# A change to a kernel

A Trainium2 kernel in raw Bass. Each change is traced through the code before it is run; then its result is given, and at the end why.

## The inputs

From the reference program:

~~~python
kernel_name = 'mk_decoder_postln_d1_seqx_r4_6f8ad3'
~~~

The reference program's inputs, by name, type and shape:

~~~text
x: float32 [1, 2048, 256]
ctx_1024: float32 [1, 1601, 256]
mask_Bx1x1xS2_bf1: bool [1, 1, 1, 1601]
L0_attn_qkv_w: float32 [768, 256]
L0_attn_proj_w: float32 [256, 256]
L0_attn_proj_b: float32 [256]
L0_attn_slopes: float32 [16]
L0_xattn_Wq: float32 [256, 256]
L0_xattn_Wk: float32 [256, 256]
L0_xattn_Wv: float32 [256, 256]
L0_xattn_Wo: float32 [256, 256]
L0_ffn_router_w: float32 [8, 256]
L0_ffn_w1: float32 [8, 1024, 256]
L0_ffn_b1: float32 [8, 1024]
L0_ffn_w2: float32 [8, 256, 1024]
L0_ffn_b2: float32 [8, 256]
~~~

## The kernel

This version passes the check below. Parts that the changes do not touch are left out, as marked.

~~~python
from contextlib import ExitStack
import concourse.bass as bass
from concourse import mybir
import numpy as np
ALU = mybir.AluOpType
ACT = mybir.ActivationFunctionType
AX = mybir.AxisListType
F32 = mybir.dt.float32
F32R = mybir.dt.float32r
BF16 = mybir.dt.bfloat16
U8 = mybir.dt.uint8
I32 = mybir.dt.int32
P = 128
N = 2048
C = 256
CT = C // P
H = 16
D = C // H
NX = 1601
NXP = -(-NX // P) * P
TT = N // P
QB = 512
NQB = N // QB
E = 8
F = 1024
FT = F // P
SB = 128
# ... lines 28 to 30 left out
NBLK = NSLOT // P
# ... lines 32 to 35 left out
WBUF = 3
ROWS = N + P
XSLOTS = 4
# ... lines 39 to 42 left out
HL = 2
BIAS_ROWS = 4
PAIR_ROWS = 3 * D
M_ROWS = BIAS_ROWS + PAIR_ROWS
S_ROWS = M_ROWS + HL
HALF = N // 2
SUM_AT = 2
LEAD = 5
RING = 3
PRING = 12
# ... lines 53 to 55 left out
TABLE = N - P + HALF
XCH = 402
MASKED = -1.0e38
SCALE = float(D) ** -0.5
# ... lines 60 to 65 stand in the diff
        self.nk = nk
        self.single = single
        self.beats = 1 if single else 2
# ... lines 69 to 75 left out
        self.nm = (4 if single else 2) * TT
        self.prologue = self.fills(0, self.nm, 1) + [("shift", 0, 0, 1, None)] + self.fills(0, self.first(LEAD), 2)
    def first(self, slot):
        return self.nm * slot // self.nb
    def fills(self, first, end, ahead, swap=0):
# ... lines 81 to 102 left out
        items = []
        slot = b + LEAD
# ... lines 105 to 128 left out
        before = h - 1
        items = self.head_items(before if isinstance(before, int) else 1)
        at = [i[0] for i in items].index("shift")
# ... lines 132 to 135 left out
        before = h - 1
        items = self.head_items(before if isinstance(before, int) else 1)
        at = [i[0] == "max" and i[3] == 1 for i in items]
# ... lines 139 to 141 left out
def layer(nc, x, xT, ctxT, mask, wqkvT, wrotT, wpT, bp, slopes, xwqT, xwkT, xwvT, xwoT, rT, w1T, b1T, w2T, b2,
          cosT, sinT, constQ, constQX, constKL, constK0, ones3, ident, identb, dist, distT, sel, pick, out):
    with ExitStack() as ctx:
        def sb(name, shape, dt=F32):
            return ctx.enter_context(nc.sbuf_tensor(name, shape, dt))
# ... lines 147 to 150 left out
        X = sb("X", [P, TT, C])
        AT = sb("AT", [P, TT, C])
        XT = sb("XT", [P, CT, N])
# ... lines 154 to 164 left out
        persistent, sb = sb, lambda name, shape, dt=F32: attention_memory.enter_context(nc.sbuf_tensor(name, shape, dt))
        attention_memory = ExitStack()
        VAf = sb("VA", [P, TT * C])
        VA = VAf[:, :].rearrange("p (t c) -> p t c", c=C)
        CXf = sb("CX", [P, CT * NXP])
        CX = CXf[:, :].rearrange("p (k n) -> p k n", k=CT)
        wset = sb("wset", [P, CT * 7 * C])
        wqkv, wrot, xwk, xwv = (wset[:, CT * a * C:CT * b * C].rearrange("p (k c) -> p k c", k=CT)
# ... lines 173 to 176 left out
        VX = sb("VX", [P, NXP // P, C])
        oper = sb("oper", [P, RING * (HALF + N)], F32R)
        QO = oper[:, 0:RING * HALF].rearrange("p (r n) -> p r n", r=RING)
        KO = oper[:, RING * HALF:].rearrange("p (r n) -> p r n", r=RING)
        VS = sb("VS", [P, RING, TT, 2 * D])
        parts = sb("parts", [P, 3, HL, QB], F32R)
        flatX = X[:, :, :].rearrange("p t c -> p (t c)")
        cosS = flatX[:, 0:N]
        sinS = flatX[:, N:2 * N]
        late = sb("late", [P, PRING - XRING, QB])
        flatXT = XT[:, :, :].rearrange("p k n -> p (k n)")
        PT = [flatXT[:, i * QB:(i + 1) * QB] for i in range(XRING)] + [late[:, i, :] for i in range(PRING - XRING)]
        QF = late[:, 0:3, :]
        ATT = late[:, :, :].rearrange("p (b k) n -> p b k n", b=2)
# ... lines 191 to 198 stand in the diff
        table0 = flatAT[:, 0:TABLE]
        OS = sb("OS", [P, QB])
        xwq = sb("xwq", [P, CT, C])
        bpS = sb("bpS", [P, C])
        idb = sb("idb", [P, P], BF16)
        dTS = sb("dTS", [P, P], BF16)
        slB = sb("slB", [P, H])
# ... lines 206 to 217 stand in the diff
        SHW = sb("SHW", [P, P])
        MT = sb("MT", [HL * TT, P], F32R)
        RC = sb("RC", [P, 4, 4, 1])
        pickS = sb("pickS", [6 * H, 3])
        attention_memory.close()
        sb = persistent
        W2R = sb("W2R", [P, E * PER])
        W1 = sb("W1", [P, WBUF, CT, F])
        HID = sb("HID", [P, 2, FT, SB])
        XS = sb("XS", [P, XSLOTS, HB2, C])
# ... lines 228 to 238 left out
        first = sb("first", [P, 2, TT])
# ... lines 240 to 245 left out
        same = sb("same", [P, E])
# ... lines 247 to 273 left out
        OL = flatXT[:, 0:TT * P].bitcast(BF16).rearrange("p (n s) -> p n s", s=P)
        OH = flatXT[:, TT * P:TT * P + TT * NBLK].bitcast(BF16).rearrange("p (n b) -> p n b", b=NBLK)
        OV = flatAT[:, 0:2 * TT * NBLK].bitcast(BF16).rearrange("p (n v b) -> p n v b", v=2, b=NBLK)
        OG = flatAT[:, 2 * TT * NBLK:5 * TT * NBLK].bitcast(BF16).rearrange("p (n v b) -> p n v b", v=3, b=NBLK)
# ... lines 278 to 288 left out
        B = [banks[:, i * QB:(i + 1) * QB] for i in range(8)]
        S = B[0:SBANKS]
        R = [banks[:, (SBANKS + 2 * i) * QB:(SBANKS + 2 * i + 2) * QB] for i in range(RSLOTS)]
        R1 = B[SBANKS:SBANKS + 2 * RSLOTS]
        OA = B[7]
# ... lines 294 to 304 left out
        s_c = sem("context_loaded")
# ... lines 306 to 308 left out
        s_xb = sem("stream_bias_added")
        s_clear = sem("operands_cleared")
# ... lines 311 to 313 left out
        s_rope = sem("rope_tables_loaded")
        s_m = sem("misc_constants_loaded")
        s_zero = sem("buffers_cleared")
        s_prep = sem("proj_ready")
        s_prepfree = sem("proj_read")
        s_chain = sem("slope_chain")
        s_q = sem("prep_value_ready")
        s_hi = sem("prep_high_ready")
        s_lo = sem("prep_parts_ready")
        s_st = [sem(f"parts_stored{i}") for i in range(3)]
        s_v = sem("v_proj_ready")
        s_vs = sem("v_proj_saved")
        s_sl = sem("slope_rows_ready")
# ... lines 327 to 330 left out
        s_const = sem("constant_rows_placed")
# ... lines 332 to 385 left out
        class Att:
            def __init__(self, name):
# ... lines 388 to 397 left out
                self.table = sem(f"{name}_bias_table_ready")
                self.zeroed = sem(f"{name}_bias_columns_zeroed")
                self.biased = sem(f"{name}_diagonal_biased")
                self.chain = sem(f"{name}_shift_chain")
                self.cols = sem(f"{name}_shift_cols_ready")
        SA, XA = Att("self"), Att("cross")
# ... lines 404 to 413 stand in the diff
        @block.sync
        def _(sp):
            sp.dma_start(XT[:, :, :], xT.rearrange("(k p) n -> p k n", p=P)).then_inc(s_x, 16)
            sp.dma_start(wqkv[:, :, :], wqkvT.rearrange("(k p) n -> p k n", p=P)).then_inc(s_w, 16)
            sp.dma_start(wrot[:, :, :], wrotT.rearrange("(k p) n -> p k n", p=P)).then_inc(s_w, 16)
            sp.dma_start(cosS, cosT).then_inc(s_rope, 16)
            sp.dma_start(sinS, sinT).then_inc(s_rope, 16)
            sp.dma_start(CX[:, :, 0:NX], ctxT.rearrange("(k p) n -> p k n", p=P)).then_inc(s_c, 16)
# ... lines 422 to 426 left out
            def store_parts(items, first):
                for n, (kind, half, c0, w) in enumerate(items):
                    i = first + n
                    sp.wait_ge(s_lo, i + 1)
                    sp.dma_start(dest[kind][:, half * P:(half + 1) * P, c0:c0 + w].rearrange("s r c -> r s c"),
                                 parts[:, i % 3, :, 0:w].bitcast(F32)).then_inc(s_st[i % 3], 16)
            def stored(count):
                for i in range(3):
                    sp.wait_ge(s_st[i], 16 * ((count - i + 2) // 3))
            sp.wait_ge(s_sl, 1)
# ... lines 437 to 445 stand in the diff
                def load_queries(h, c):
                    head = bass.ds(h * D, D)
                    ld = A.loaded[c]
                    for g in range(2):
                        q = QF32[64 * g + BIAS_ROWS:64 * g + M_ROWS, c, :]
                        cols = slice(g * HALF, (g + 1) * HALF)
                        sp.dma_start(q[0:2 * D, :], qsrc[0:2, head, cols]).then_inc(ld, 16)
                        sp.dma_start(q[2 * D:3 * D, :], qsrc[0, head, cols]).then_inc(ld, 16)
                def load_keys(h, c):
                    head = bass.ds(h * D, D)
                    ld = A.loaded[c]
                    for g in range(2):
                        k = KF32[64 * g + BIAS_ROWS:64 * g + M_ROWS, c, 0:plan.nk * P]
                        sp.dma_start(k[0:2 * D, :], ksrc[0:1, head, :].to_broadcast([2, D, plan.nk * P])).then_inc(ld, 16)
                        sp.dma_start(k[2 * D:3 * D, :], ksrc[1, head, :]).then_inc(ld, 16)
                        if alibi:
                            sp.dma_start(KF32[64 * g + 1:64 * g + BIAS_ROWS:2, c, :],
                                         slD[bass.ds(h * 6, 6), :][0:4:2, :]).then_inc(ld, 16)
                def place_shift(h, c):
                    if alibi:
                        sp.wait_ge(A.freed, plan.max_end(h))
                        for g in range(2):
                            cols = slice(g * HALF, (g + 1) * HALF)
                            q = QF32[64 * g:64 * g + BIAS_ROWS, c, :]
                            sp.dma_start(q[0:BIAS_ROWS:2, :], slD[bass.ds(h * 6, 6), cols][0:4:2, :]).then_inc(A.shift_loaded, 16)
                            sp.dma_start(q[1:BIAS_ROWS:2, :], negD[:, cols].to_broadcast([2, HALF])).then_inc(A.shift_loaded, 16)
                    sp.wait_ge(A.freed, plan.shift_end(h))
                    for g in range(2):
                        for s in range(HL):
# ... lines 475 to 497 stand in the diff
                        load_queries(h, h)
                    store_parts(PREP2[4:], NPREP + 4)
                    stored(NPREP + len(PREP2))
# ... lines 501 to 564 left out
        def _(pool):
# ... lines 566 to 576 left out
            pool.memset(VS[:, :, :, D:2 * D], 0.0).then_inc(s_zero, 1)
            pool.memset(zeros[:, :], 0.0)
            pool.wait_ge(s_zero, 2)
            pool.memset(VS[:, :, :, D:D + 1], 1.0).then_inc(s_zero, 1)
            pool.iota(base[:, :], pattern=[[1, TABLE]], base=P - N, channel_multiplier=-1,
                      allow_small_or_imprecise_dtypes=True).then_inc(s_base, 1)
            pool.wait_ge(s_base, 1)
            pool.tensor_scalar(base[:, :], base[:, :], 0.0, None, ALU.min).then_inc(s_base, 1)
            pool.wait_ge(s_base, 2)
# ... lines 586 to 592 stand in the diff
                alibi = A is SA
                cuts = [TABLE * i // 8 for i in range(9)]
                def stage(h, c):
                    if alibi:
                        pool.tensor_tensor(DB[:, c, :], dTS[:, :], sl8[:, bass.ds(h, 1)].to_broadcast([P, P]), ALU.mult)
                    pool.tensor_copy(VS[:, c, 0:nk, 0:D], V[:, 0:nk, bass.ds(h * D, D)]).then_inc(A.v, 1)
                def table(h, c, piece):
                    lo, hi = cuts[piece], cuts[piece + 1]
                    dst = table0 if isinstance(h, int) and h == 0 else tables[c]
                    pool.tensor_tensor(dst[:, lo:hi], base[:, lo:hi], sl8[:, bass.ds(h, 1)].to_broadcast([P, hi - lo]),
                                       ALU.mult).then_inc(A.table, 1)
                def step(h, c, turn):
                    whole = isinstance(h, int)
                    ahead = not (whole and (h == 0 or h + 2 >= H))
# ... lines 607 to 612 left out
                    for kt in range(nk):
                        if kt == 0:
                            pool.wait_ge(A.shift_loaded, (h + 1) * 16 * 8)
                        else:
                            at = 4 * (kt - 1) + plan.order(kt - 1).index(kt // 4)
                            pool.wait_ge(A.scores, plan.nu * h + (at + 1))
                        pool.sem_inc(s_cue, 1)
# ... lines 620 to 625 stand in the diff
                            stage(h + 2, (c + 2) % RING)
                            pool.wait_ge(A.v, h + 3)
                            pool.wait_ge(A.freed, plan.ring_before(h))
                        elif ahead and 2 <= kt <= 9:
                            pool.sem_inc(s_cue, 1)
                            table(h + 2, (c + 2) % RING, kt - 2)
                            pool.wait_ge(A.table, 8 * h + (15 + kt))
# ... lines 633 to 654 stand in the diff
                head_steps(pool, step)
            pool.wait_ge(s_k, 16 * 7)
            pool.wait_ge(s_sl, 2)
            attention(SA, SELF, VA)
            pool.wait_ge(SA.scores, SELF.nu * H)
            for r in range(RING):
                for g in range(2):
                    pool.tensor_scalar(QO[64 * g:64 * g + 1, r, :], base[64 * g:64 * g + 1, 0:HALF], 0.0, 1.0,
                                       ALU.mult, ALU.add).then_inc(s_qone, 1)
# ... lines 664 to 700 left out
            for c in range(2):
                half = slice(c * TT, (c + 1) * TT)
# ... lines 703 to 713 left out
            for i in range(NTILES):
# ... lines 715 to 717 left out
                for j in range(HB2):
                    blk = i * HB2 + j
                    if blk:
                        pool.wait_ge(s_add, 16 * blk)
                    pool.wait_ge(s_ysv, blk + 1)
                    pool.indirect_dma_start(sumD[:, :], bass.IndirectOffsetOnAxis(ap=owner[:, blk:blk + 1], axis=0),
# ... lines 724 to 761 stand in the diff
                def ring_item(item, pos, bank, h, c):
                    kind, a, b, ahead, edge = item
                    slot = (R1 if plan.single else R)[bank % plan.slots]
                    if pos >= plan.slots:
                        pe.wait_ge(A.freed, pos + (1 - plan.slots))
                    if kind == "max":
                        c2 = (c + ahead) % RING
                        if edge == "first":
                            pe.wait_ge(A.loaded[c2], loads_due(h, c, ahead))
                        g = a // (TT // 2)
                        col = a % (TT // 2) * P
                        for n in range(plan.beats):
                            k0 = (plan.beats * b + n) * ch
                            mm = pe.matmul(slot[:, n * QB:n * QB + ch], QO[64 * g:64 * g + M_ROWS, c2, col:col + P],
# ... lines 776 to 820 left out
                def step(h, c, turn):
# ... lines 822 to 824 left out
                    pos = plan.ring_before(h)
# ... lines 826 to 828 left out
                    off = 0
                    for b in range(plan.nb):
# ... lines 831 to 834 left out
                        for token in plan.sequence(b):
# ... lines 836 to 842 left out
                            elif not first:
                                pv_batch(plan.nb - 1, h - 1, (c - 1) % RING, int(token[1]))
                        for beat in beats:
                            next(beat)
                pos = 0
# ... lines 848 to 854 stand in the diff
                end = plan.ring_before(H)
                for _ in ring_item(("sum", 0, 0, 0, None), end, end, H - 1, 0):
                    pass
            def project_norm(call, A, plan, w):
                pe.wait_ge(A.freed, plan.ring_before(H) + 1)
                b0 = call * NG * CT
                def turn_heads(g):
                    if g:
                        pe.wait_ge(s_att, b0 + CT * g)
                    for k in range(CT):
                        for q in range(GT4):
                            mm = pe.transpose(B[k][:, q * P:(q + 1) * P], AT[:, GT4 * g + q, k * P:(k + 1) * P], idf[:, :])
                        mm.then_inc(s_tr, 1)
                def project(g):
# ... lines 869 to 871 left out
                    for q in range(GT4):
                        for k in range(CT):
                            mm = pe.matmul(B[2 + q // 2][:, q % 2 * C:(q % 2 + 1) * C], ATT[:, g % 2, k, q * P:(q + 1) * P],
# ... lines 875 to 877 left out
                def turn_stream(g):
# ... lines 879 to 881 left out
                    for k in range(CT):
                        for q in range(GT4):
                            mm = pe.transpose(B[4 + k][:, q * P:(q + 1) * P], X[:, GT4 * g + q, k * P:(k + 1) * P], idf[:, :])
                        mm.then_inc(s_xt, 1)
                def router(g):
                    pe.wait_ge(s_xts, b0 + CT * (g + 1))
                    for t in range(GT4 * g, GT4 * (g + 1)):
                        for k in range(CT):
                            mm = pe.matmul(B[7][:, t * E:(t + 1) * E], XT[:, k, t * P:(t + 1) * P], rS[:, k, :],
# ... lines 891 to 903 left out
                if call:
                    router(NG - 3)
                    router(NG - 2)
# ... lines 907 to 920 stand in the diff
            project_norm(1, XA, CROSS, xwo)
            pe.wait_ge(s_aux, 16)
            pe.wait_ge(s_cnt, 1)
            pe.matmul(B[6][:, 0:P], held[:, :, :].rearrange("p t e -> p (t e)"), onesB[:, :], start=True, stop=True,
                      skip_group_check=True).then_inc(s_sum, 1)
            pe.matmul(B[5][:, 0:TT * E], lower[:, :], held[:, :, :].rearrange("p t e -> p (t e)"), start=True, stop=False,
# ... lines 927 to 932 left out
            for n in range(2 * TT):
# ... lines 934 to 936 left out
                mm = pe.matmul(B[0][:, 0:2 * NBLK], OL[:, n, :], OV[:, n, :, :].rearrange("p v b -> p (v b)"),
# ... lines 938 to 940 left out
            for n in range(2 * TT):
                mm = pe.matmul(B[1][:, 0:3 * NBLK], OL[:, n, :], OG[:, n, :, :].rearrange("p v b -> p (v b)"),
# ... lines 943 to 946 left out
            HB, OB, XB = B[0:4], B[4:6], B[6:8]
# ... lines 948 to 956 left out
            def first_layer(i):
# ... lines 958 to 960 left out
                for n in range(HB_TILE):
                    if i >= 2:
                        pe.wait_ge(s_gelu, (i - 2) * HB_TILE + n + 1)
                    for q in range(HEADS_OF_F):
                        f = HEADS_OF_F * n + q
                        for k in range(CT):
                            mm = pe.matmul(HB[2 * b + n][:, q * SB:(q + 1) * SB], W1[:, i % WBUF, k, f * P:(f + 1) * P],
                                           XST[:, b, k, :], start=(k == 0), stop=(k == CT - 1), skip_group_check=True)
                    mm.then_inc(s_hid, 1)
            def second_layer(i, at):
# ... lines 971 to 974 left out
                for f in range(FT):
                    mm = pe.matmul(OB[b][:, 0:C], HID[:, b, f, :], W2R[:, bass.ds(at + f * C, C)],
# ... lines 977 to 982 left out
            for i in range(NTILES):
# ... lines 984 to 986 left out
                if i:
                    second_layer(i - 1, at)
                at = expert_at(i)
# ... lines 990 to 1012 stand in the diff
                    if not (isinstance(h, int) and h == 0):
                        act.wait_ge(A.freed, plan.ring_before(h + 1))
                    act.activation(OS[:, :], OA, ACT.Copy).then_inc(A.saved, 1)
                def step(h, c, turn):
                    first = isinstance(h, int) and h == 0
# ... lines 1018 to 1033 left out
            def transposes(call):
# ... lines 1035 to 1047 left out
                for g in range(NG):
# ... lines 1049 to 1056 left out
                    for q in range(GT4):
                        act.activation(X[:, GT4 * g + q, :], X[:, GT4 * g + q, :], ACT.Identity, bias=varG[:, p, 5, q:q + 1],
                                       scale=varG[:, p, 4, q:q + 1]).then_inc(s_xn, 1)
# ... lines 1060 to 1066 stand in the diff
            act.activation(odds[:, 1, :], odds[:, 0, :], ACT.Exp).then_inc(s_ge, 1)
            def save_rows(i):
                act.wait_ge(s_xst, i + 1)
                if i >= 2:
                    act.wait_ge(s_hid, (i - 1) * HB_TILE)
                act.activation(XST[:, i % 2, :, :].rearrange("p k n -> p (k n)"), B[6 + i % 2][:, 0:CT * SB], ACT.Copy).then_inc(s_xss, 1)
            def normalize(g):
                act.wait_ge(s_nF, g + 1)
                for t in range(4 * g, 4 * g + 4):
                    act.activation(X[:, t, :], AT[:, t, :], ACT.Identity, bias=varF[:, 5, t:t + 1],
                                   scale=varF[:, 4, t:t + 1]).then_inc(s_outn, 1)
# ... lines 1078 to 1080 left out
            for i in range(NTILES):
                b = i % 2
                act.wait_ge(s_b1[b], 16 * (i // 2 + 1))
                for n in range(HB_TILE):
# ... lines 1085 to 1087 left out
                    for q in range(HEADS_OF_F):
                        f = HEADS_OF_F * n + q
                        ins = act.activation(HID[:, b, f, :], HB[2 * b + n][:, q * SB:(q + 1) * SB], ACT.Gelu,
# ... lines 1091 to 1102 left out
        def _(dve):
            links = {}
            def link(ins, s):
# ... lines 1106 to 1141 stand in the diff
            link(dve.tensor_tensor(slRowB[:, 1:2], slRow[:, 1:2], slRowB[:, 0:1].bitcast(F32), ALU.subtract), s_chain)
# ... lines 1143 to 1159 stand in the diff
                def ring_item(item, pos, bank, h, c):
                    kind, a, b, ahead, edge = item
                    slot = (R1 if plan.single else R)[bank % plan.slots]
                    x0 = b * HALF - a * P
                    biased = kind == "max" and alibi and x0 < P - 1
                    if alibi and edge == "first":
                        dve.wait_ge(A.table, 8 * h + 8 * (1 + ahead))
                    dve.wait_ge(A.filled, pos + 1)
                    if biased:
                        dve.sem_inc(s_seen, 1)
                    if kind == "max":
                        if plan.single:
                            dve.tensor_reduce(CM[:, a, b:b + 1], slot[:, 0:ch], AX.X, ALU.max).then_inc(A.freed, 1)
                        elif not alibi:
                            dve.tensor_reduce(CM[:, a, b:b + 1], slot.rearrange("p (n k) -> p n k", n=2)[:, :, 0:ch],
                                              AX.XY, ALU.max).then_inc(A.freed, 1)
                        elif not biased:
                            dve.tensor_reduce(CM[:, a, b:b + 1], slot, AX.X, ALU.max).then_inc(A.freed, 1)
# ... lines 1178 to 1184 stand in the diff
                            dve.wait_ge(A.freed, pos + 1)
                            dve.tensor_reduce(NM[:, :], CM[:, :, 0:2 * (3 - plan.beats)], AX.X, ALU.max, negate=True).then_inc(A.chain, 1)
                            dve.wait_ge(A.chain, n + 1)
                            dve.tensor_copy(SHW[:, 0:TT].bitcast(F32R), NM[:, :]).then_inc(A.chain, 1)
                            dve.wait_ge(A.chain, n + 2)
                            dve.tensor_tensor(SHW[:, TT:2 * TT].bitcast(F32R), NM[:, :], SHW[:, 0:TT], ALU.subtract).then_inc(A.cols, 1)
# ... lines 1191 to 1200 left out
                def step(h, c, turn):
                    pos, bank, off = plan.ring_before(h), plan.static_before(h, c), 0
                    for b in range(plan.nb):
                        if alibi:
                            tile = S[(c * plan.nu + 4 * b) % SBANKS][:, b % 4 * P:(b % 4 + 1) * P]
                            dve.wait_ge(A.scores, plan.nu * h + (4 * b + 1))
                            dve.tensor_tensor(tile, tile, DB[:, c, :], ALU.add).then_inc(A.biased, 1)
                        for item in plan.ring_items(b, h):
                            ring_item(item, pos + off, bank + off, h, c)
                            off += 1
# ... lines 1211 to 1216 stand in the diff
                ring_item(("sum", 0, 0, 0, None), end, end, H - 1, 0)
            def group_norms(call):
                for g in range(NG):
# ... lines 1220 to 1230 left out
                    dve.tensor_scalar(varG[:, p, 0, :], aggG[:, p, :, 1], EPS, None, ALU.add).then_inc(s_grp, 1)
                    dve.wait_ge(s_gsd, call * NG + g + 1)
                    link(dve.reciprocal(varG[:, p, 2, :], varG[:, p, 1, :]), s_ln)
                    link(dve.tensor_tensor(varG[:, p, 3, :], varG[:, p, 2, :], varG[:, p, 2, :], ALU.mult), s_ln)
                    link(dve.tensor_tensor(varG[:, p, 3, :], varG[:, p, 3, :], varG[:, p, 0, :], ALU.mult), s_ln)
                    link(dve.tensor_scalar(varG[:, p, 3, :], varG[:, p, 3, :], -0.5, 1.5, ALU.mult, ALU.add), s_ln)
                    link(dve.tensor_tensor(varG[:, p, 4, :], varG[:, p, 2, :], varG[:, p, 3, :], ALU.mult), s_ln)
# ... lines 1238 to 1246 stand in the diff
            def glink(ins):
                gc[0] += 1
                ins.then_inc(s_gc, 1)
# ... lines 1250 to 1360 left out
    pos = np.arange(N)
# ... lines 1362 to 1417 left out
~~~

## The check

Each version is built for the chip and then run in the instruction-level simulator with its race detector on. The run must end, and the outputs must be finite and agree with the reference within bounds. A version can fail by a data race, a semaphore race, a deadlock, NaN or inf, wrong values, a read of memory that it has not written, or a refusal by the build. The simulator fills memory that was never written with NaN and refuses most reads of bytes that still belong to an earlier tile. The race detector takes semaphore waits and drains, with what follows from them, as order. Queue order serves between TensorE's matmuls and transposes, except in the row-tile case below; on another engine it does not order a compute instruction's write after an earlier compute instruction's read, whatever the distance. It also counts as data races, when nothing orders them, two engines on one PSUM bank and 32-partition quadrant, reads included; two matmuls from different row tiles of one tiling mode into one bank and quadrant; and two Pool instructions in which different Q7 cores both read or both write the same 16 partitions, the cores being counted from each operand's start partition. A wait on an engine's compute instruction covers its earlier compute instructions. Most reads of SBUF or PSUM bytes last written under another tensor's name are refused, padding included.

## Change 1, to the kernel above

~~~diff
--- before.py
+++ after.py
@@ -60,6 +60,7 @@
 MAX_BIAS = 8.0
 EPS = 1e-5
 GT4 = 4
+BIASED_BESIDE = 5
 NG = TT // GT4
 class Plan:
     def __init__(self, nk, chunk, causal, single, vparts, sequences):
@@ -191,8 +192,9 @@
         scratch = late[:, 3, :]
         DB = sb("DB", [P, RING, P])
         flatAT = AT[:, :, :].rearrange("p t c -> p (t c)")
-        T1 = flatAT[:, 0:2 * QB].rearrange("p (b n) -> p b n", b=2)
-        T2 = flatAT[:, 2 * QB:4 * QB].rearrange("p (b n) -> p b n", b=2)
+        flatVX = VX[:, :, :].rearrange("p t c -> p (t c)")
+        T1 = flatVX[:, 0:2 * QB].rearrange("p (b n) -> p b n", b=2)
+        T2 = flatVX[:, 2 * QB:4 * QB].rearrange("p (b n) -> p b n", b=2)
         slopeF = flatAT[0:6 * H, 4 * QB:4 * QB + N]
         tables = [CXf[:, 0:TABLE], wset[:, 0:TABLE],
                   parts[:, :, :, :].rearrange("p a b c -> p (a b c)")[:, 0:TABLE].bitcast(F32)]
@@ -206,12 +208,10 @@
         mU8 = scratch[64:65, 0:(NX + 3) // 4].bitcast(U8)[:, 0:NX]
         posS, negS, mRow = rows[0:2, :], rows[32:33, :], rows[64:65, 0:NXP].bitcast(F32R)
         sl8 = sb("sl8", [P, H])
-        slR = scratch[:, QB - H:QB]
-        slPF = sb("slPF", [P, 3, H])
-        slP = sb("slP", [P, 3, H], BF16)
         slRow = sb("slRow", [6 * H, 8])
         slRowB = sb("slRowB", [6 * H, 4], F32R)
         skip = [sb("skip", [P, 2 * QB], BF16)[:, :], wset[:, TABLE:TABLE + QB].bitcast(BF16)]
+        skip0 = [skip[0], OS[:, :].bitcast(BF16)]
         CM = sb("CM", [P, TT, 4])
         NM = sb("NM", [P, TT])
         zeros = sb("zeros", [P, P])
@@ -404,10 +404,20 @@
         block = ctx.enter_context(nc.Block())
         def items_of(kind, n):
             return [(kind, half, c * n, n) for half in range(CT) for c in range(4)]
-        PREP1 = items_of("q", QB) + items_of("k", QB) + items_of("xk", NXP // 4)
+        ROPE = items_of("q", QB)[0:4] + items_of("k", QB)[0:4] + items_of("q", QB)[4:] + items_of("k", QB)[4:]
+        NOW, BESIDE = 8, 16
+        PREP1 = ROPE + items_of("xk", NXP // 4)
         PREP2 = items_of("xq", QB)
         dest = {"q": qD, "k": kD, "xk": kxD, "xq": qxD}
         NPREP = len(PREP1)
+        NVX = NXP // P
+        beside_rope = 2 * (BESIDE - NOW)
+        beside_keys = beside_rope + NPREP - BESIDE
+        def values_beside(n):
+            if n < beside_rope:
+                return []
+            first = (n - beside_rope) if n < beside_keys else beside_keys - beside_rope + 3 * (n - beside_keys)
+            return list(range(min(first, NVX), min(first + (1 if n < beside_keys else 3), NVX)))
         def head_steps(engine, body):
             for h in range(H):
                 body(h, h % RING, h // RING)
@@ -437,9 +447,7 @@
             sp.dma_start(slD, slopeF).then_inc(s_slout, 16)
             sp.wait_ge(s_rows, 2)
             sp.dma_start(negD, negS).then_inc(s_neg, 16)
-            store_parts(PREP1[0:16], 0)
-            sp.wait_ge(s_q, 16)
-            sp.dma_start(X[:, :, :], x.rearrange("(t p) c -> p t c", p=P)).then_inc(s_m, 16)
+            store_parts(PREP1[0:NOW], 0)
             def attention_loads(A, plan, qsrc, ksrc):
                 alibi = A is SA
                 QF32, KF32 = QO.bitcast(F32), KO.bitcast(F32)
@@ -475,23 +483,33 @@
                             t0 = s * TT + g * TT // 2
                             sp.dma_start(QF32[64 * g + M_ROWS + s:64 * g + M_ROWS + s + 1, c, :],
                                          MT[t0:t0 + TT // 2, :].bitcast(F32)).then_inc(A.shift_loaded, 16)
+                def place_positions(r):
+                    sp.wait_ge(s_clear, r + 1)
+                    for g in range(2):
+                        sp.dma_start(KF32[64 * g:64 * g + BIAS_ROWS:2, r, :],
+                                     posS).then_inc(s_const, 16)
                 if alibi:
-                    for r in range(RING):
-                        sp.wait_ge(s_clear, r + 1)
-                        for g in range(2):
-                            sp.dma_start(KF32[64 * g:64 * g + BIAS_ROWS:2, r, :],
-                                         posS).then_inc(s_const, 16)
-                    stored(16)
+                    for r in range(RING - 1):
+                        place_positions(r)
                     sp.wait_ge(s_slout, 16)
                     sp.wait_ge(s_neg, 16)
+                    sp.wait_ge(s_const, 16 * 2 * (RING - 1))
+                    stored(NOW)
+                    load_keys(0, 0)
+                    load_queries(0, 0)
+                    store_parts(PREP1[NOW:BESIDE], NOW)
+                    load_keys(1, 1)
+                    load_queries(1, 1)
+                    sp.wait_ge(s_q, BESIDE)
+                    sp.dma_start(X[:, :, :], x.rearrange("(t p) c -> p t c", p=P)).then_inc(s_m, 16)
+                    place_positions(RING - 1)
                     sp.wait_ge(s_const, 16 * 2 * RING)
-                for h in range(RING):
-                    load_keys(h, h)
-                    if alibi:
-                        load_queries(h, h)
-                if alibi:
-                    store_parts(PREP1[16:], 16)
+                    load_keys(2, 2)
+                    load_queries(2, 2)
+                    store_parts(PREP1[BESIDE:], BESIDE)
                 else:
+                    for h in range(RING):
+                        load_keys(h, h)
                     store_parts(PREP2[0:4], NPREP)
                     stored(NPREP + 4)
                     for h in range(RING):
@@ -586,7 +604,7 @@
             def clear(r):
                 pool.tensor_scalar(QO[:, r, :], base[:, 0:HALF], 0.0, None, ALU.mult)
                 pool.tensor_scalar(KO[:, r, :], base[:, 0:N], 0.0, 1.0, ALU.mult, ALU.add).then_inc(s_clear, 1)
-            for r in range(RING):
+            for r in range(RING - 1):
                 clear(r)
             def attention(A, plan, V):
                 nk = plan.nk
@@ -620,6 +638,10 @@
                         g, col = kt // 8, kt % 8 * P
                         pool.tensor_copy(QO[64 * g:64 * g + BIAS_ROWS, c, col:col + P], zeros[64 * g:64 * g + BIAS_ROWS, :]).then_inc(A.zeroed, 1)
                         pool.wait_ge(A.zeroed, TT * h + (kt + 1))
+                        if h == BIASED_BESIDE:
+                            pool.wait_ge(s_m, 16 * 4)
+                            pool.tensor_tensor(X[:, kt, :], X[:, kt, :], bpS[:, :], ALU.add).then_inc(s_xb, 1)
+                            pool.wait_ge(s_xb, kt + 1)
                         if ahead and kt == 1:
                             pool.wait_ge(A.pv, plan.nb * h)
                             pool.sem_inc(s_cue, 1)
@@ -633,22 +655,20 @@
                 if alibi:
                     pool.wait_ge(s_base, 2)
                     pool.wait_ge(s_slout, 16)
-                    pool.wait_ge(s_q, 16)
                     for piece in range(8):
                         table(0, 0, piece)
                     pool.wait_ge(s_vs, TT)
-                    stage(0, 0)
-                    pool.wait_ge(s_vs, TT + NXP // P)
+                    for h in range(RING):
+                        stage(h, h)
+                    clear(RING - 1)
+                    pool.wait_ge(s_vs, TT + NVX)
+                    for piece in range(8):
+                        table(1, 1, piece)
                     for i in range(3):
                         pool.wait_ge(s_st[i], 16 * (NPREP // 3))
-                    for h in range(1, RING):
-                        stage(h, h)
-                        for piece in range(8):
-                            table(h, h, piece)
-                    pool.wait_ge(s_m, 16 * 4)
-                    pool.tensor_tensor(X[:, :, :], X[:, :, :], bpS[:, :].unsqueeze(1).to_broadcast([P, TT, C]), ALU.add).then_inc(s_xb, 1)
+                    for piece in range(8):
+                        table(2, 2, piece)
                     pool.wait_ge(A.table, 8 * RING)
-                    pool.wait_ge(s_xb, 1)
                 else:
                     for h in range(RING):
                         stage(h, h)
@@ -724,38 +744,52 @@
                                             YS[:, i % 2, j, :], None, compute_op=ALU.add).then_inc(s_add, 16)
         @block.tensor
         def _(pe):
-            def prep(items, first):
-                for n, (kind, half, c0, w) in enumerate(items):
-                    i = first + n
-                    wt, off = {"q": (wqkv, 0), "k": (wqkv, C), "xk": (xwk, 0), "xq": (xwq, 0)}[kind]
-                    src = CX if kind == "xk" else XT
-                    if i >= 2:
+            def prep(i, part, pair):
+                kind, half, c0, w = (PREP1 + PREP2)[i]
+                wt, off = {"q": (wqkv, 0), "k": (wqkv, C), "xk": (xwk, 0), "xq": (xwq, 0)}[kind]
+                rope = kind in "qk"
+                if part == 0:
+                    if rope and i >= 2:
                         pe.wait_ge(s_prepfree, i - 1)
-                    for k in range(CT):
-                        mm = pe.matmul(B[2 * (i % 2)][:, 0:w], wt[:, k, off + half * P:off + (half + 1) * P],
-                                       src[:, k, c0:c0 + w], start=(k == 0), stop=(k == CT - 1))
-                    if kind in "qk":
-                        for k in range(CT):
-                            mm = pe.matmul(B[2 * (i % 2) + 1][:, 0:w], wrot[:, k, off + half * P:off + (half + 1) * P],
-                                           src[:, k, c0:c0 + w], start=(k == 0), stop=(k == CT - 1))
+                    elif not rope and (i >= BESIDE + 2):
+                        pe.wait_ge(s_lo, i - 1)
+                    src, wt = (CX if kind == "xk" else XT), wt
+                else:
+                    src, wt = XT, wrot
+                for k in range(CT):
+                    mm = pe.matmul(pair[part][:, 0:w], wt[:, k, off + half * P:off + (half + 1) * P],
+                                   src[:, k, c0:c0 + w], start=(k == 0), stop=(k == CT - 1))
+                if part == 1 or not rope:
                     mm.then_inc(s_prep, 1)
-            def v_proj(src, wt, off, n, first):
-                for t in range(n):
-                    i = first + t
-                    if i >= 2:
-                        pe.wait_ge(s_vs, i - 1)
-                    for k in range(CT):
-                        mm = pe.matmul(B[4 + i % 2][:, 0:C], src[:, k, t * P:(t + 1) * P], wt[:, k, off:off + C],
-                                       start=(k == 0), stop=(k == CT - 1))
-                    mm.then_inc(s_v, 1)
+            def v_proj(src, wt, off, t, i, bank):
+                for k in range(CT):
+                    mm = pe.matmul(bank[:, 0:C], src[:, k, t * P:(t + 1) * P], wt[:, k, off:off + C],
+                                   start=(k == 0), stop=(k == CT - 1))
+                mm.then_inc(s_v, 1)
             pe.wait_ge(s_x, 16)
             pe.wait_ge(s_w, 32)
-            prep(PREP1[0:16], 0)
-            v_proj(XT, wqkv, 2 * C, TT, 0)
-            pe.wait_ge(s_c, 16 * 6)
-            pe.wait_ge(s_zero, 3)
-            prep(PREP1[16:], 16)
-            v_proj(CX, xwv, 0, NXP // P, TT)
+            for i in range(NOW):
+                for part in range(2):
+                    prep(i, part, B[2 * (i % 2):2 * (i % 2) + 2])
+            for t in range(TT):
+                if t >= 2:
+                    pe.wait_ge(s_vs, t - 1)
+                v_proj(XT, wqkv, 2 * C, t, t, B[4 + t % 2])
+            def beside_maxima(n):
+                if n < beside_rope:
+                    i = NOW + n // 2
+                    prep(i, n % 2, ((B[0], B[1]), (B[2], B[7]))[i % 2])
+                elif n < beside_keys:
+                    if n == beside_rope:
+                        pe.wait_ge(s_prepfree, BESIDE)
+                        pe.wait_ge(s_c, 16 * 6)
+                        pe.wait_ge(s_zero, 3)
+                    i = BESIDE + n - beside_rope
+                    prep(i, 0, (B[2 * (i % 2)],))
+                for t in values_beside(n):
+                    if t >= 2:
+                        pe.wait_ge(s_vs, TT + t - 1)
+                    v_proj(CX, xwv, 0, t, TT + t, (B[1], B[7])[t % 2])
             def attention(A, plan):
                 alibi = A is SA
                 nk, ch = plan.nk, plan.chunk
@@ -848,7 +882,12 @@
                 for item in plan.prologue:
                     for _ in ring_item(item, pos, pos, -1, RING - 1):
                         pass
+                    if alibi and pos < plan.nm:
+                        beside_maxima(pos)
                     pos += 1
+                if alibi:
+                    pe.wait_ge(s_lo, NPREP)
+                    pe.wait_ge(s_vs, TT + NVX)
                 head_steps(pe, step)
                 for part in range(plan.vparts):
                     pv_batch(plan.nb - 1, H - 1, (H - 1) % RING, part)
@@ -907,14 +946,15 @@
                 turn_stream(NG - 1)
                 if call:
                     router(NG - 1)
-            pe.wait_ge(s_prepfree, NPREP)
-            pe.wait_ge(s_vs, TT + NXP // P)
+            pe.wait_ge(s_prepfree, NOW)
+            pe.wait_ge(s_vs, TT)
             pe.wait_ge(s_k, 16 * 7)
             attention(SA, SELF)
             project_norm(0, SA, SELF, wp)
             pe.wait_ge(s_xts, NG * CT)
-            prep(PREP2, NPREP)
-            pe.wait_ge(s_prepfree, NPREP + len(PREP2))
+            for i in range(NPREP, NPREP + len(PREP2)):
+                prep(i, 0, (B[2 * (i % 2)],))
+            pe.wait_ge(s_lo, NPREP + len(PREP2))
             pe.wait_ge(s_mrow, 16 * 2 * RING)
             pe.wait_ge(s_qone, 2 * RING)
             attention(XA, CROSS)
@@ -990,23 +1030,32 @@
             second_layer(NTILES - 1, at)
         @block.scalar
         def _(act):
-            def prep(items, first):
-                for n, (kind, half, c0, w) in enumerate(items):
-                    i = first + n
-                    act.wait_ge(s_q, i + 1)
+            def prep(first, end):
+                for i in range(first, end):
+                    kind, half, c0, w = (PREP1 + PREP2)[i]
+                    if kind in "qk":
+                        act.wait_ge(s_q, i + 1)
+                    else:
+                        act.wait_ge(s_prep, i + 1)
                     if i >= 3:
                         act.wait_ge(s_st[i % 3], 16 * (i // 3))
-                    act.activation(parts[:, i % 3, 0, 0:w], QF[:, i % 3, 0:w], ACT.Copy).then_inc(s_hi, 1)
-            def v_save(V, n, first):
+                    src = QF[:, i % 3, 0:w] if kind in "qk" else B[2 * (i % 2)][:, 0:w]
+                    act.activation(parts[:, i % 3, 0, 0:w], src, ACT.Copy, scale=SCALE if kind == "xq" else 1.0).then_inc(s_hi, 1)
+            def v_save(V, n, first, pair):
                 for t in range(n):
-                    i = first + t
-                    act.wait_ge(s_v, i + 1)
-                    act.activation(V[:, t, :], B[4 + i % 2][:, 0:C], ACT.Copy).then_inc(s_vs, 1)
+                    act.wait_ge(s_v, first + t + 1)
+                    act.activation(V[:, t, :], pair[t % 2][:, 0:C], ACT.Copy).then_inc(s_vs, 1)
             HB = B[0:4]
-            prep(PREP1[0:16], 0)
-            v_save(VA, TT, 0)
-            prep(PREP1[16:], 16)
-            v_save(VX, NXP // P, TT)
+            prep(0, NOW)
+            v_save(VA, TT, 0, B[4:6])
+            prep(NOW, BESIDE)
+            saved = 0
+            for n in range(beside_rope, 2 * TT):
+                if n < beside_keys:
+                    prep(BESIDE + n - beside_rope, BESIDE + n - beside_rope + 1)
+                for t in values_beside(n):
+                    act.wait_ge(s_v, TT + t + 1)
+                    act.activation(VX[:, t, :], (B[1], B[7])[t % 2][:, 0:C], ACT.Copy).then_inc(s_vs, 1)
             def attention(A, plan):
                 def save(h):
                     act.wait_ge(A.pv, plan.nb * (h + 1))
@@ -1060,7 +1109,7 @@
                 save_stream(NG - 1)
             attention(SA, SELF)
             transposes(0)
-            prep(PREP2, NPREP)
+            prep(NPREP, NPREP + len(PREP2))
             attention(XA, CROSS)
             transposes(1)
             act.wait_ge(s_odds, 1)
@@ -1106,36 +1155,32 @@
                 links[s] = links.get(s, 0) + 1
                 ins.then_inc(s, 1)
                 dve.wait_ge(s, links[s])
-            def prep(items, first):
-                n = len(items)
-                for s in range(n + 1):
-                    if s < n:
-                        i = first + s
-                        kind, half, c0, w = items[s]
-                        dve.wait_ge(s_prep, i + 1)
-                        if i >= 3:
-                            dve.wait_ge(s_lo, i - 2)
-                        if kind in "qk":
-                            if i >= 2:
-                                dve.wait_ge(s_q, i - 1)
-                            dve.tensor_tensor(T1[:, i % 2, 0:w], B[2 * (i % 2)][:, 0:w], cosS[:, c0:c0 + w], ALU.mult)
-                            ins = dve.tensor_tensor(T2[:, i % 2, 0:w], B[2 * (i % 2) + 1][:, 0:w], sinS[:, c0:c0 + w], ALU.mult)
-                            ins.then_inc(s_prepfree, 1)
-                            dve.wait_ge(s_prepfree, i + 1)
-                            dve.tensor_tensor(QF[:, i % 3, 0:w], T1[:, i % 2, 0:w], T2[:, i % 2, 0:w], ALU.add).then_inc(s_q, 1)
-                        else:
-                            dve.tensor_scalar(QF[:, i % 3, 0:w], B[2 * (i % 2)][:, 0:w], SCALE if kind == "xq" else 1.0, None,
-                                              ALU.mult).then_inc(s_prepfree, 1)
-                            dve.wait_ge(s_prepfree, i + 1)
-                            dve.sem_inc(s_q, 1)
-                    if s >= 1:
-                        i, w = first + s - 1, items[s - 1][3]
-                        dve.wait_ge(s_hi, i + 1)
-                        dve.tensor_tensor(parts[:, i % 3, 1, 0:w], QF[:, i % 3, 0:w], parts[:, i % 3, 0, 0:w].bitcast(F32),
-                                          ALU.subtract).then_inc(s_lo, 1)
+            def rope(i, pair):
+                kind, half, c0, w = PREP1[i]
+                dve.wait_ge(s_prep, i + 1)
+                if i >= 3:
+                    dve.wait_ge(s_lo, i - 2)
+                if i >= 2:
+                    dve.wait_ge(s_q, i - 1)
+                dve.tensor_tensor(T1[:, i % 2, 0:w], pair[0][:, 0:w], cosS[:, c0:c0 + w], ALU.mult)
+                dve.tensor_tensor(T2[:, i % 2, 0:w], pair[1][:, 0:w], sinS[:, c0:c0 + w], ALU.mult).then_inc(s_prepfree, 1)
+                dve.wait_ge(s_prepfree, i + 1)
+                dve.tensor_tensor(QF[:, i % 3, 0:w], T1[:, i % 2, 0:w], T2[:, i % 2, 0:w], ALU.add).then_inc(s_q, 1)
+            def low(i):
+                kind, half, c0, w = (PREP1 + PREP2)[i]
+                dve.wait_ge(s_hi, i + 1)
+                high = parts[:, i % 3, 0, 0:w].bitcast(F32)
+                if kind in "qk":
+                    dve.tensor_tensor(parts[:, i % 3, 1, 0:w], QF[:, i % 3, 0:w], high, ALU.subtract).then_inc(s_lo, 1)
+                else:
+                    dve.scalar_tensor_tensor(out=parts[:, i % 3, 1, 0:w], in0=B[2 * (i % 2)][:, 0:w],
+                                             scalar=SCALE if kind == "xq" else 1.0, in1=high,
+                                             op0=ALU.mult, op1=ALU.subtract).then_inc(s_lo, 1)
+            dve.memset(slopeF, 1.0).then_inc(s_chain, 1)
+            dve.memset(SHW[:, :], 0.0).then_inc(s_chain, 1)
+            links[s_chain] = 2
+            dve.wait_ge(s_chain, 2)
             dve.wait_ge(s_k, 16 * 7)
-            link(dve.memset(slopeF, 1.0), s_chain)
-            link(dve.memset(SHW[:, :], 0.0), s_chain)
             link(dve.tensor_scalar(slRow[:, 1:2], slRow[:, 0:1], MAX_BIAS, None, ALU.mult), s_chain)
             link(dve.tensor_copy(slRowB[:, 0:1], slRow[:, 1:2]), s_chain)
             link(dve.memset(slRowB[:, 2:3].bitcast(F32), 0.0), s_chain)
@@ -1143,17 +1188,24 @@
             link(dve.tensor_tensor(slRow[:, 3:6], slRowB[:, 0:3].bitcast(F32), pickS[:, :], ALU.mult), s_chain)
             link(dve.tensor_reduce(slRow[:, 6:7], slRow[:, 3:6], AX.X, ALU.add), s_chain)
             dve.tensor_scalar(slopeF, slopeF, slRow[:, 6:7], None, ALU.mult).then_inc(s_sl, 1)
-            link(dve.tensor_scalar(sl8[:, :], slB[:, :], MAX_BIAS, None, ALU.mult), s_chain)
-            link(dve.tensor_copy(slP[:, 0, :], sl8[:, :]), s_chain)
-            link(dve.tensor_tensor(slR[:, :], sl8[:, :], slP[:, 0, :], ALU.subtract), s_chain)
-            link(dve.tensor_copy(slP[:, 1, :], slR[:, :]), s_chain)
-            link(dve.tensor_tensor(slP[:, 2, :], slR[:, :], slP[:, 1, :], ALU.subtract), s_chain)
-            dve.tensor_copy(slPF[:, :, :], slP[:, :, :]).then_inc(s_sl, 1)
+            dve.tensor_scalar(sl8[:, :], slB[:, :], MAX_BIAS, None, ALU.mult).then_inc(s_sl, 1)
+            dve.wait_ge(s_rope, 32)
+            for i in range(NOW):
+                rope(i, B[2 * (i % 2):2 * (i % 2) + 2])
+                if i:
+                    low(i - 1)
+            low(NOW - 1)
             link(dve.memset(mRow.bitcast(F32), MASKED), s_mask)
             dve.tensor_scalar(mRow[:, 0:NX], mU8[:, :], -1.0, -MASKED, ALU.add, ALU.mult).then_inc(s_mask, 1)
-            dve.wait_ge(s_rope, 32)
-            prep(PREP1[0:16], 0)
-            prep(PREP1[16:], 16)
+            def beside_maxima(n):
+                if n < beside_rope:
+                    i = NOW + n // 2
+                    if n % 2:
+                        rope(i, ((B[0], B[1]), (B[2], B[7]))[i % 2])
+                    elif n:
+                        low(i - 1)
+                elif n <= beside_keys:
+                    low(BESIDE + n - beside_rope - 1)
             def attention(A, plan):
                 alibi = A is SA
                 ch = plan.chunk
@@ -1178,7 +1230,7 @@
                         else:
                             src = table0 if isinstance(h, int) and h + ahead == 0 else tables[(c + ahead) % RING]
                             at = x0 + N - P
-                            dve.tensor_tensor_reduce(skip[bank % 2], slot, src[:, at:at + HALF], 1.0, -3.0e38,
+                            dve.tensor_tensor_reduce((skip0 if h + ahead == 0 else skip)[bank % 2], slot, src[:, at:at + HALF], 1.0, -3.0e38,
                                                      ALU.add, ALU.max, CM[:, a, b:b + 1]).then_inc(A.freed, 1)
                         if edge == "last":
                             n = (h + ahead) * 2
@@ -1211,6 +1263,8 @@
                 pos = 0
                 for item in plan.prologue:
                     ring_item(item, pos, pos, -1, RING - 1)
+                    if alibi and pos < plan.nm:
+                        beside_maxima(pos)
                     pos += 1
                 head_steps(dve, step)
                 end = plan.ring_before(H)
@@ -1238,9 +1292,10 @@
                     dve.scalar_tensor_tensor(out=varG[:, p, 5, :], in0=aggG[:, p, :, 0], scalar=-1.0, in1=varG[:, p, 4, :],
                                              op0=ALU.mult, op1=ALU.mult).then_inc(s_gsc, 1)
             attention(SA, SELF)
-            dve.wait_ge(s_xb, 1)
+            dve.wait_ge(s_xb, TT)
             group_norms(0)
-            prep(PREP2, NPREP)
+            for i in range(NPREP, NPREP + len(PREP2)):
+                low(i)
             attention(XA, CROSS)
             group_norms(1)
             gc = [0]
~~~

### Trace

Step 1. The hunks, in order.
- BIASED_BESIDE = 5.
- T1/T2 move from AT to VX.
- slR, slPF, slP are removed; skip0 adds OS as bf16 scratch.
- PREP1 is reordered: half 0 of q and k, half 1, then xk. NOW=8, BESIDE=16, NPREP=24, NVX=13, beside_rope=16, beside_keys=24.
- SP: loads of head 0 follow 8 stores; X load, place_positions(2) and later stores move.
- Pool: clear(2) moves after the stages; the bias add becomes 16 adds at h=5; table order changes.
- PE: prep, v_proj, beside_maxima on B0, B1, B2, B7; new waits on s_lo, s_vs.
- Act: prep reads PSUM directly for xk/xq; value saves interleave.
- DVE: rope and low replace prep; slope chain shortened, mask row moved, skip0 used; s_xb wait becomes TT.

Step 2. T1/T2 in VX. VX has 13*256=3328 columns and T1/T2 use 0..2047, under the same tensor name. Does a value save overwrite them before `QF = T1 + T2` of item 15 has read them? PE waits only `s_prepfree, BESIDE`, which covers the multiplies and not that add. Act, the writer, has already run prep(8,16), whose last trip waits `s_q, 16`, the increment of that very add. That wait orders it.

Step 3. table0 is AT 0..2943 and slopeF is AT 2048..4095 on 96 partitions. Pool lost `s_q, 16`, which guarded T1/T2 in AT; these are gone from AT. The slopeF overlap stays behind `s_slout, 16`. sl8 is behind `s_sl, 2`, with two increments left on DVE.

Step 4. skip0[1] is OS, 512 fp32 = 1024 bf16, enough for HALF. DVE writes it only where h+ahead==0, positions 0..31. Act's save(0) has no A.freed wait; could it overlap? It waits A.pv. PE reaches that after prologue items whose position p waits `A.freed, p-1`; the head-1 items from position 33 on wait 32 or more. Ordered. Head 1 uses skip[1] in wset 2944..3455, which are xwv bytes. The last xwv matmul is at n=25, and DVE waits for a later `A.filled`; matmuls complete in program order (the Trainium skill, TensorE).

Step 5. PE banks. The ring of SELF has two-bank slots; with OA=B[7] and the chosen banks, it is consistent with B3..B6, although the SBANKS line is left out. B3 was last read by item 7: `s_prepfree, NOW`. B4/B5: `s_vs, TT`. Item 8 part 0 at n=0 writes B0 after s_prepfree>=7 (item 6). Item 9 writes B2 at n=2 after 8, then B7. Item 15 at n=14 waits 14 (item 13). Key 16 at n=16 waits 16, so B0/B1/B2/B7 are all read. Key 18 waits s_lo>=17, low(16), itself after Act's s_hi 17: both readers of B0 are done. Values alternate B1/B7; t=2 waits s_vs 17 (t=0), t=12 waits 27 (t=10). After the prologue `s_lo, 24` and `s_vs, 29` free the score banks and OA.

Step 6. Counts. Values: n=16..23 give t=0..7, n=24 gives 8,9,10, n=25 gives 11,12: 13 in all. nm for two-beat SELF is 32, so n=25 is reached. DVE low: low(7) precedes attention; n=2 gives low(8), n=14 gives low(14), n=16 gives low(15), n=24 gives low(23). Total 24.

Step 7. Does the interleaving lock? PE at n=4 needs rope(8), run by DVE at n=1. PE at n=16 needs rope(15), at DVE n=15, with item 15 already issued. PE key i needs low(i-2), at DVE n=i-1. Act key 19 needs store 16, hence SP past s_q 16 and s_clear 3. Pool reaches clear(2) after s_slout and s_vs 16 only. DVE's first wait on A.table 8 needs table(0,0), independent of the prologue. The 16 for head 1 needs s_vs 29, reached by n=25, while head 1 begins at position 33. No cycle.

Step 8. SP loads. Heads 0..2 read rows 0..47, half 0, stored by items 0..7; `stored(NOW)` covers them. Heads 8..15 read half 1, items 8..15, and `stored(16)` is gone. Is this an unordered DRAM read? Act's trips 16, 17, 18 wait s_st[1]>=80, s_st[2]>=80, s_st[0]>=96, covering stores through 15. Their s_hi leads to s_lo, and SP's `store_parts(PREP1[BESIDE:])` waits s_lo up to 24 before any later load. Ordered by a chain of waits. s_const: four DMAs make 64, then 96, matching both waits.

Step 9. X load overwrites cos/sin, after s_q 16, hence after every rope multiply. At h=5 Pool waits `s_m, 64`, adds, then waits `s_xb, kt+1`. The copy at start partition 64*g, when g is 1, and the full-height add use different Q7 cores for the same partitions. The A.zeroed wait before and the s_xb wait after separate them. This block belongs to alibi: kt==0 waits 8 shift DMAs, which only SELF issues. Sixteen adds meet `s_xb, TT`.

Step 10. Pool tables. table(1) writes wset after s_vs 29, which follows all key and value matmuls. table(2) writes parts after eight stores per slot. Stages 0..2 need VA, behind s_vs 16. `A.table, 24` covers all before the steps.

Step 11. DVE and PREP2. The two memsets give s_chain 2 and links starts at 2. Rope keeps s_lo i-2 for QF and s_q i-1 for T1/T2. For PREP2, Act writes parts, once tables[2], on a PE increment instead of DVE's s_q; PE passed `A.freed, ring_before(H)+1`, so table reads are done. low takes one PSUM and one SBUF input, which is legal. SCALE is 0.25, exact, so high plus low still equals the value. PE item 24 waits s_lo 23, already met; its banks are free through s_xts, after group norms.

Step 12. Left-out lines might name slPF, s_q or s_mask; nothing printed shows a reader broken by the change. The mask row is still computed before cross attention, and SP's printed stores of items 0..7 do not wait for it.

Step 13. No fault was found. The riskiest new access is the later read of half 1 of qD/kD without `stored(16)`; Act's `s_st` waits leading to SP's `s_lo` wait close it. Next are the value saves over T1/T2, closed by Act's `s_q` wait. The forecast is a pass.

Verdict before the run: it passes the check (chance of passing: 80 in 100).

### Result

The version passed the check. It also gave the right result on a Trainium2 chip.

## Why change 1 passed

A near version failed with a data race:

~~~text
RaceCondition: Serialization hazard (Pool instruction with Q7 core 4 reading SBUF partitions 64-79 then Pool instruction with Q7 core 0 reading SBUF partitions 64-79): the earlier instruction is Pool instruction #208 and engine Pool is only synchronized with Pool instructions through #207 when the current instruction issues; two Q7 cores both reading, or both writing, the same 16 SBUF partitions at the same time can corrupt data and hang the Pool engine (seen on trn2 hardware). Make the Pool engine wait for the earlier instruction's completion before it issues the current one.
Earlier instruction:
[cut]
~~~

From that version to this one:

~~~diff
--- before.py
+++ after.py
@@ -642,4 +642,5 @@
                             pool.wait_ge(s_m, 16 * 4)
                             pool.tensor_tensor(X[:, kt, :], X[:, kt, :], bpS[:, :], ALU.add).then_inc(s_xb, 1)
+                            pool.wait_ge(s_xb, kt + 1)
                         if ahead and kt == 1:
                             pool.wait_ge(A.pv, plan.nb * h)
~~~

The easiest place to break is the bias add moved into `h == BIASED_BESIDE`. Each of its 16 adds covers all partitions from start 0, so Q7 core 4 reads partitions 64-79. For `kt >= 8` the shift copy reads `zeros[64 * g:64 * g + BIAS_ROWS, :]` from start 64, so core 0 reads those same partitions. The checker calls two Pool instructions of this kind a race unless a wait or an explicit drain orders them on Pool; the check's rules state this, and the message asks for the wait.

`pool.wait_ge(A.zeroed, TT * h + (kt + 1))` separates each copy from the following add. `pool.wait_ge(s_xb, kt + 1)` separates each add from the next copy, and it is the one line the near version lacks. There the message has core 4 reading 64-79, then core 0 reading 64-79, with Pool synchronized only through #207 while the earlier instruction is #208.

The likely pair is the add at kt 10 and the copy at kt 11. From kt 2 to kt 9 the table piece's `pool.wait_ge(A.table, 8 * h + (15 + kt))` follows the add and covers it; from kt 10 nothing printed does. The chip run gave the right result for the passing version. The near version on a chip: not run.

The trace in hindsight. Step 9 decided it: it named the differing cores and both closing waits, though step 13 ranked the half-1 reads as riskier.

Step 4 is false in "which are xwv bytes". By the operand widths (3C, 2C, C, C, in name order) xwv likely begins at 3072, so 2944..3071 belong to xwk. Its last matmul, at n=23, still precedes head 1.

Step 7 is false in "after s_slout and s_vs 16 only": Pool also waits `s_k`, `s_sl`, `s_zero` and `s_base` before `clear(RING - 1)`. No cycle follows.

The bank layout in step 5, the SELF-only claim in step 9 and the unseen readers in step 12 leaned on left-out lines; the pass shows no fault there in the simulator.

To carry over. When a full-height Pool instruction is moved in among Pool instructions that start at partition 64, check for a completion wait on both sides on every trip, including the trips where a neighbouring conditional instruction and its wait are absent.
